# Pool-side causal masking of the attention probabilities: how the engine paces itself before each masking instruction

A Trainium2 kernel in raw Bass, reviewed for correctness before it was run.

## The reference

~~~python
import numpy as np
import jax
import jax.numpy as jnp
def _softmax(x, axis=-1):
    return jax.nn.softmax(x, axis=axis)
def _gelu(x):
    return jax.nn.gelu(x, approximate=True)
def _silu(x):
    return jax.nn.silu(x)
def _sigmoid(x):
    return jax.nn.sigmoid(x)
def _layernorm(x, axis=-1, eps=1e-05):
    m = jnp.mean(x, axis=axis, keepdims=True)
    v = jnp.var(x, axis=axis, keepdims=True)
    return (x - m) / jnp.sqrt(v + eps)
def _scatter_add(tgt, idx, src, axis=0):
    return tgt.at[idx].add(src)
def _segment_sum(src, seg, n):
    return jax.ops.segment_sum(src, seg, n)
kernel_name = 'mk_macaron_d1_jaxref_r8_bac1ad'
def setup_inputs(seed: int=0):
    np.random.seed(seed)
    _w = jnp.asarray
    def _L0_attn_setup():
        import jax, jax.numpy as jnp
        import numpy as np
        N_HEADS = 16
        EPS = 1e-06
        key = jax.random.key(seed)
        ks = jax.random.split(key, 10)
        B, T, D = (2, 256, 128)
        x = jax.random.normal(ks[0], (B, T, D), dtype=jnp.float32)
        norm_w = jnp.ones((D,), dtype=jnp.float32)
        bound = float(np.sqrt(6.0 / (D + D)))
        def lin(k):
            return jax.random.uniform(k, (D, D), dtype=jnp.float32, minval=-bound, maxval=bound)
        Wq, Wk, Wv, Wo = (lin(ks[1]), lin(ks[2]), lin(ks[3]), lin(ks[4]))
        bq = jnp.zeros((D,), dtype=jnp.float32)
        bk = jnp.zeros((D,), dtype=jnp.float32)
        bv = jnp.zeros((D,), dtype=jnp.float32)
        bo = jnp.zeros((D,), dtype=jnp.float32)
        return {'x': x, 'norm_w': norm_w, 'Wq': Wq, 'bq': bq, 'Wk': Wk, 'bk': bk, 'Wv': Wv, 'bv': bv, 'Wo': Wo, 'bo': bo}
    _L0_attn_in = _L0_attn_setup()
    def _L0_ffn_setup():
        import jax, jax.numpy as jnp
        import numpy as np
        D_MODEL = 128
        MLP_DIM = 512
        N_EXPERTS = 8
        B, T = (4, 128)
        key = jax.random.key(seed)
        ks = jax.random.split(key, 7)
        scale_in = (1.0 / D_MODEL) ** 0.5
        scale_out = (1.0 / MLP_DIM) ** 0.5
        bound_g = (1.0 / D_MODEL) ** 0.5
        w_gate = jax.random.uniform(ks[0], (D_MODEL, N_EXPERTS), minval=-bound_g, maxval=bound_g, dtype=jnp.float32)
        b_gate = jax.random.uniform(ks[1], (N_EXPERTS,), minval=-bound_g, maxval=bound_g, dtype=jnp.float32)
        W1 = jax.random.uniform(ks[2], (N_EXPERTS, D_MODEL, MLP_DIM), minval=-scale_in, maxval=scale_in, dtype=jnp.float32)
        b1 = jnp.zeros((N_EXPERTS, MLP_DIM), dtype=jnp.float32)
        W2 = jax.random.uniform(ks[3], (N_EXPERTS, MLP_DIM, D_MODEL), minval=-scale_out, maxval=scale_out, dtype=jnp.float32)
        b2 = jnp.zeros((N_EXPERTS, D_MODEL), dtype=jnp.float32)
        x = jax.random.normal(ks[4], (B, T, D_MODEL), dtype=jnp.float32)
        return {'x': x, 'w_gate': w_gate, 'b_gate': b_gate, 'W1': W1, 'b1': b1, 'W2': W2, 'b2': b2}
    _L0_ffn_in = _L0_ffn_setup()
    _d = {'L0_attn_x': _L0_attn_in['x'], 'L0_attn_norm_w': _L0_attn_in['norm_w'], 'L0_attn_Wq': _L0_attn_in['Wq'], 'L0_attn_bq': _L0_attn_in['bq'], 'L0_attn_Wk': _L0_attn_in['Wk'], 'L0_attn_bk': _L0_attn_in['bk'], 'L0_attn_Wv': _L0_attn_in['Wv'], 'L0_attn_bv': _L0_attn_in['bv'], 'L0_attn_Wo': _L0_attn_in['Wo'], 'L0_attn_bo': _L0_attn_in['bo'], 'L0_ffn_w_gate': _L0_ffn_in['w_gate'], 'L0_ffn_b_gate': _L0_ffn_in['b_gate'], 'L0_ffn_W1': _L0_ffn_in['W1'], 'L0_ffn_b1': _L0_ffn_in['b1'], 'L0_ffn_W2': _L0_ffn_in['W2'], 'L0_ffn_b2': _L0_ffn_in['b2']}
    _x0 = _d['L0_attn_x']
    _d['L0_attn_x'] = jax.random.normal(jax.random.fold_in(jax.random.key(seed), 1), (8, 256, 128), dtype=_x0.dtype)
    del _x0
    return _d
def reference(L0_attn_x, L0_attn_norm_w, L0_attn_Wq, L0_attn_bq, L0_attn_Wk, L0_attn_bk, L0_attn_Wv, L0_attn_bv, L0_attn_Wo, L0_attn_bo, L0_ffn_w_gate, L0_ffn_b_gate, L0_ffn_W1, L0_ffn_b1, L0_ffn_W2, L0_ffn_b2):
    def _L0_attn_ref(x, norm_w, Wq, bq, Wk, bk, Wv, bv, Wo, bo):
        import jax, jax.numpy as jnp
        import numpy as np
        N_HEADS = 16
        EPS = 1e-06
        B, T, D = x.shape
        H = N_HEADS
        hd = D // H
        xn = x * jax.lax.rsqrt(jnp.mean(x * x, axis=-1, keepdims=True) + EPS) * norm_w
        q = (xn @ Wq.T + bq).reshape(B, T, H, hd).transpose(0, 2, 1, 3)
        k = (xn @ Wk.T + bk).reshape(B, T, H, hd).transpose(0, 2, 1, 3)
        v = (xn @ Wv.T + bv).reshape(B, T, H, hd).transpose(0, 2, 1, 3)
        scale = 1.0 / jnp.sqrt(jnp.asarray(hd, dtype=x.dtype))
        scores = jnp.einsum('bhqd,bhkd->bhqk', q, k) * scale
        causal = jnp.triu(jnp.ones((T, T), dtype=bool), k=1)
        scores = jnp.where(causal, jnp.asarray(-jnp.inf, dtype=scores.dtype), scores)
        attn = jax.nn.softmax(scores, axis=-1)
        out = jnp.einsum('bhqk,bhkd->bhqd', attn, v)
        out = out.transpose(0, 2, 1, 3).reshape(B, T, D)
        out = out @ Wo.T + bo
        return xn + out
    def _L0_ffn_ref(x, w_gate, b_gate, W1, b1, W2, b2):
        import jax, jax.numpy as jnp
        import numpy as np
        D_MODEL = 128
        MLP_DIM = 512
        N_EXPERTS = 8
        B, T = (4, 128)
        b, t, d = x.shape
        x_flat = x.reshape(b * t, d)
        logits = x_flat @ w_gate + b_gate
        probs = jax.nn.softmax(logits, axis=-1)
        route_p = jnp.max(probs, axis=-1)
        route_idx = jnp.argmax(probs, axis=-1)
        h = jnp.einsum('nd,edm->enm', x_flat, W1) + b1[:, None, :]
        h = jax.nn.relu(h)
        y = jnp.einsum('enm,emd->end', h, W2) + b2[:, None, :]
        n = b * t
        out = y[route_idx, jnp.arange(n)] * route_p[:, None]
        return out.reshape(b, t, d)
    x = L0_attn_x
    x = x + 0.5 * _L0_ffn_ref(_layernorm(x, axis=-1), L0_ffn_w_gate, L0_ffn_b_gate, L0_ffn_W1, L0_ffn_b1, L0_ffn_W2, L0_ffn_b2)
    x = x + _L0_attn_ref(_layernorm(x, axis=-1), L0_attn_norm_w, L0_attn_Wq, L0_attn_bq, L0_attn_Wk, L0_attn_bk, L0_attn_Wv, L0_attn_bv, L0_attn_Wo, L0_attn_bo)
    x = x + 0.5 * _L0_ffn_ref(_layernorm(x, axis=-1), L0_ffn_w_gate, L0_ffn_b_gate, L0_ffn_W1, L0_ffn_b1, L0_ffn_W2, L0_ffn_b2)
    return x
_drawn_inputs = setup_inputs
def setup_inputs(seed=0):
    import zlib
    import numpy as np
    out = dict(_drawn_inputs(seed))
    spreads = {'L0_attn_norm_w': (1.0, 0.2),
     'L0_attn_bq': (0.0, 0.8),
     'L0_attn_bk': (0.0, 0.8),
     'L0_attn_bv': (0.0, 0.1),
     'L0_attn_bo': (0.0, 0.1),
     'L0_ffn_b1': (0.0, 0.8),
     'L0_ffn_b2': (0.0, 0.424)}
    factors = {'L0_ffn_b_gate': 6.653}
    for name, (base, spread) in spreads.items():
        noise = np.random.default_rng([zlib.crc32(name.encode()), seed]).standard_normal(out[name].shape)
        drawn = base * np.exp(spread * noise) if base else spread * noise
        out[name] = jnp.asarray(drawn.astype(out[name].dtype))
    for name, factor in factors.items():
        out[name] = (out[name] * factor).astype(out[name].dtype)
    return out
~~~

## The kernel before

This version passed the check below.

Parts that the change does not touch are left out, as marked.

~~~python
from contextlib import ExitStack
import numpy as np
import concourse.bass as bass
from concourse import mybir
F32 = mybir.dt.float32
BF16 = mybir.dt.bfloat16
I32 = mybir.dt.int32
U32 = mybir.dt.uint32
ALU = mybir.AluOpType
ACT = mybir.ActivationFunctionType
AX = mybir.AxisListType
P = 128
D = 128
B, T = 8, 256
NT = B * T // P
NQ = NT // 4
NE, HID = 8, 512
HC = HID // P
NS = NT + NE - 1
WCOLS = HID + HC + D
ECOLS = WCOLS + HC * D
AHEAD = 5
NOTOK = NT * P
NH, HD = 16, 8
NPAIR = NH // 2
BLK = 6
JROWS = BLK * HD
SROWS = 2 * JROWS
MROW = SROWS
KROWS = MROW + 3
LN_EPS, RMS_EPS = 1e-5, 1e-6
NEG = -1e30
SCALE = 1.0 / float(np.sqrt(np.float32(HD)))
C_ID, C_UP, C_MS, C_ONE, C_J, C_REV, C_T = 0, 128, 256, 384, 512, 528, 536
C_MHALF = C_T + NS
C_PLACE = C_MHALF + 4
C_TOK = C_PLACE + P
C_SELF = C_TOK + NT
C_END = C_SELF + NS
def constants():
    c = np.zeros((P, C_END), np.float32)
    i = np.arange(P)
    c[:, C_ID:C_ID + P] = np.eye(P)
    c[:, C_UP:C_UP + P] = i[:, None] < i[None, :]
    c[:, C_MS:C_MS + P] = np.where(i[None, :] > i[:, None], NEG, 0)
    c[:, C_ONE:C_ONE + P] = 1
    c[:, C_J:C_J + NT] = P * np.arange(NT)
    c[:, C_REV:C_REV + NE] = NE - np.arange(NE)
    c[:, C_T:C_T + NS] = np.arange(NS)
    c[:, C_MHALF:C_MHALF + 4] = -0.5
    c[:, C_PLACE:C_PLACE + P] = i
    c[:, C_TOK:C_TOK + NT] = P * np.arange(NT) + i[:, None] - NOTOK
    c[:, C_SELF:C_END] = NOTOK + P * np.arange(NS) + i[:, None]
    return c
def build(nc, x_in, wqkvo, cols_in, rows_in, w_gate, experts_in, const_in, out):
    ctx = ExitStack()
    with ctx:
        def sb(name, shape, dt=F32):
            return ctx.enter_context(nc.sbuf_tensor(name, shape, dt))
        def sem(name):
            return ctx.enter_context(nc.semaphore(name))
        def sems(name, n):
            return [sem(f"{name}{i}") for i in range(n)]
        bank = [ctx.enter_context(nc.psum_tensor(f"bank{i}", [P, 512], F32)) for i in range(8)]
        x = sb("x", [P, NT, D])
        xn = sb("xn", [P, NT, D])
        cst = sb("cst", [P, C_END])
        cb = sb("cb", [P, C_J], BF16)
        wt = sb("wt", [P, 4, D])
        cols = sb("cols", [P, 3])
        rows = sb("rows", [P, 4 * D])
        experts = sb("experts", [P, NE, ECOLS])
        wg = sb("wg", [D, NE])
        ident = cst[:, C_ID:C_ID + P]
        ident_b = cb[:, C_ID:C_ID + P]
        norm_w, bv, bo = (rows[:, i * D:(i + 1) * D] for i in range(3))
        b_gate = rows[:, 3 * D:3 * D + NE]
        st6 = sb("st6", [P, NT, 6])
        mv = sb("mv", [P, NT, 2])
        vs = sb("vs", [P, NT])
        rs = sb("rs", [P, NT])
        gT = sb("gT", [P, 2, 512])
        lg = sb("lg", [P, NT, NE])
        sh = sb("sh", [P, NT, NE])
        ex = sb("ex", [P, NT, NE])
        mx = sb("mx", [P, NT])
        den = sb("den", [P, NT])
        pr = sb("pr", [P, NT])
        oh = sb("oh", [P, NT, NE])
        pick = sb("pick", [P, NT, NE])
        best = sb("best", [P, NT])
        onehot = sb("onehot", [P, NT, NE], BF16)
        before = sb("before", [P, NE, NT])
        keep = sb("keep", [P, NE, NT])
        base = sb("base", [P, NE, NT])
        cnt = sb("cnt", [P, NE])
        gtj = sb("gtj", [P, NE, NT])
        ntl = sb("ntl", [P, NE])
        endt = sb("endt", [P, NE])
        begt = sb("begt", [P, NE])
        ones8 = sb("ones8", [P, NE])
        slotb = sb("slotb", [P, NE, NT])
        slotm = sb("slotm", [P, NT, NE])
        slotf = sb("slotf", [P, NT])
        sloti = sb("sloti", [P, NT], I32)
        tilei = sb("tilei", [P, NT], I32)
        tilef = sb("tilef", [P, NT])
        lane = sb("lane", [P, NT])
        hot_tile = sb("hot_tile", [P, NT, NS])
        hot_lane = sb("hot_lane", [P, NT, P])
        tokm = sb("tokm", [P, NT])
        tokf = sb("tokf", [P, NS])
        tok_s = sb("tok_s", [P, NS], U32)
        tok_g = sb("tok_g", [P, NS], U32)
        geq = sb("geq", [P, NS, NE])
        tef = sb("tef", [P, NS])
        te = sb("te", [P, NS], I32)
        zero = sb("zero", [P, D])
        xs_sb = sb("xs_sb", [P, 4, D])
        ew = sb("ew", [P, 4, WCOLS])
        xsT = sb("xsT", [P, 2, P])
        hT = sb("hT", [P, 2, HC, P])
        ys_sb = sb("ys_sb", [P, 4, D])
        yg = sb("yg", [P, NT, D])
        res = sb("res", [P, 4, D])
        xnT = sb("xnT", [P, 2, 4 * P])
        qkr = sb("qkr", [P, 2, 2, 4 * P])
        spl = sb("spl", [P, 2, 3, 2, 4 * P], BF16)
        v = sb("v", [P, NT, D])
        va = sb("va", [P, 2, 2, NH, 32])
        qz = [sb(f"qz{i}", [P, 2, 2, 4, T], BF16) for i in range(2)]
        ks = [sb(f"ks{i}", [P, NPAIR, T], BF16) for i in range(2)]
        mh = sb("mh", [P, 2, 2, 2, 4])
        mr = sb("mr", [P, 2, 2, 8])
        mb = sb("mb", [P, 2, 2, 3, 8], BF16)
        mT = sb("mT", [24, 2, T], BF16)
        pT = sb("pT", [P, 6, 512])
        oT = [sb(f"oT{i}", [P, 2, T]) for i in range(2)]
        rl = sb("rl", [P, 2, NPAIR, 2])
        an = sb("an", [P, 2, D])
        anT = sb("anT", [P, T])
        xn_d = nc.dram_tensor("xn_d", [NOTOK + 1, D], F32, kind="Internal").ap()
        y_d = nc.dram_tensor("y_d", [NOTOK + NS * P, D], F32, kind="Internal").ap()
        sp_d = nc.dram_tensor("sp_d", [B * 2 * BLK * P, T], BF16, kind="Internal").ap()
        x_in_s = sems("x_loaded", NQ)
        cst_s = sem("const_loaded")
        gate_s = sem("gate_loaded")
        attw_s = sem("attn_weights_loaded")
        zero_s = sem("zero_set")
        cb_s = sem("const_bf16")
        notok_s = sem("no_token_row_zeroed")
        static_s = sem("static_buffers_set")
        final_s = sems("out_written", NQ)
        ln_st = sems("ln_stats", 3)
        ln_mv = sems("ln_meanvar", 3)
        ln_vs = sems("ln_shifted_var", 3)
        ln_rs = sems("ln_scale", 3)
        ln_xn = sems("ln_normalised", 3)
        g_T = sems("gate_transposed", 2)
        g_Tc = sems("gate_transpose_copied", 2)
        g_lg = sems("gate_logits", 2)
        r_ch = sems("route_chain", 2)
        r_sh = sems("route_shifted", 2)
        r_ex = sems("route_exp", 2)
        r_oh = sems("route_onehot", 2)
        r_cnt = sems("route_counts", 2)
        r_te = sems("route_tile_experts", 2)
        r_hi = sems("route_hot_tile", 2)
        r_lo = sems("route_hot_lane", 2)
        r_inv = sems("route_inverse", 2)
        r_tok = sems("route_tokens", 2)
        xn_st = sems("xn_stored", 2)
        e_all = sem("experts_loaded")
        e_w = sems("expert_weights_copied", 2)
        e_xs = [sems(f"tile_gathered{f}_", 4) for f in range(2)]
        e_T = sems("sorted_transposed", 2)
        e_Tc = sems("sorted_transpose_copied", 2)
        e_h = sems("hidden_product", 2)
        e_ha = sems("hidden_relu_act", 2)
        e_hd = sems("hidden_relu_dve", 2)
        e_y = sems("out_product", 2)
        e_yc = sems("out_copied", 2)
        e_st = [sems(f"out_scattered{f}_", 4) for f in range(2)]
        y_ld = [sems(f"y_loaded{f}_", NQ) for f in range(2)]
        comb = sems("combined", 2)
        w_nw = sem("weights_scaled")
        q_res = sem("residual_chain")
        q_T = sem("quad_transposed")
        q_Tc = sem("quad_transpose_copied")
        q_qk = sem("quad_qk_product")
        q_v = sem("quad_v_product")
        q_vc = sem("quad_v_copied")
        q_s1 = sem("quad_split1")
        q_r = sem("quad_split1_rest")
        q_s2 = sem("quad_split2")
        q_spl = sem("quad_split3")
        q_std = sems("quad_splits_stored", NQ)
        a_va = sem("attn_v_spread")
        a_stk = [sems(f"stack_loaded{i}_", 2) for i in range(2)]
        a_s = sem("scores_q")
        a_mx = sem("scores_max")
        a_mch = sem("max_split_chain")
        a_mb = sem("max_split")
        a_mt = sem("max_transposed")
        a_mtc = sem("max_transpose_copied")
        a_m = sems("max_rows_loaded", 2)
        a_st = sem("scores_k")
        a_e = sem("exp_done")
        a_pm = sem("exp_masked")
        a_pv = sem("pv_done")
        a_ot = sem("attn_out_copied")
        a_oT = sem("attn_out_transposed")
        a_rl = sem("attn_recip")
        a_an = sem("attn_normalised")
        a_aT = sem("attn_norm_transposed")
        a_aTc = sem("attn_norm_transpose_copied")
        a_wo = sem("attn_projected")
        a_x = sem("attn_added")
        def need(eng, s, n):
            if not isinstance(n, int) or n > 0:
                eng.wait_ge(s, n)
        MM_BANK = dict(skip_group_check=True)
        block = ctx.enter_context(nc.Block())
        t_rows = BLK * P
        @block.sync
        def _(sp):
            xv = x_in.rearrange("(t p) d -> p t d", p=P)
            for q in range(NQ):
                sp.dma_start(x[:, 4 * q:4 * q + 4, :], xv[:, 4 * q:4 * q + 4, :]).then_inc(x_in_s[q], 16)
            sp.dma_start(cst[:, :], const_in).then_inc(cst_s, 16)
            sp.dma_start(wg[:, :], w_gate).then_inc(gate_s, 16)
            sp.dma_start(rows[:, :], rows_in.partition_broadcast(P)).then_inc(gate_s, 16)
            sp.dma_start(wt[:, :, :], wqkvo).then_inc(attw_s, 16)
            sp.dma_start(cols[:, :], cols_in).then_inc(attw_s, 16)
            for e in range(NE):
                sp.dma_start(experts[:, e, :], experts_in[e * P:(e + 1) * P, :]).then_inc(e_all, 16)
            sp.wait_ge(zero_s, 1)
            sp.dma_start(xn_d[NOTOK:NOTOK + 1, :], zero[0:1, :]).then_inc(notok_s, 16)
            def tok_view(dram, q):
                return dram[4 * q * P:4 * (q + 1) * P, :].rearrange("(t p) d -> p t d", p=P)
            def xn_stores(f):
                for q in range(NQ):
                    sp.wait_ge(ln_xn[2 * f], q + 1)
                    sp.dma_start(tok_view(xn_d, q), xn[:, 4 * q:4 * q + 4, :]).then_inc(xn_st[f], 16)
            def y_loads(f):
                for k in range(4):
                    sp.wait_ge(e_st[f][k], 16 * ((NS - k + 3) // 4))
                for q in range(NQ):
                    sp.dma_start(yg[:, 4 * q:4 * q + 4, :], tok_view(y_d, q)).then_inc(y_ld[f][q], 16)
            def split_stores(q):
                sp.wait_ge(q_spl, q + 1)
                for t, plan in ((0, ((0, 3, 0, 0), (3, 2, 1, 0), (5, 1, 2, 0))),
                                (1, ((0, 3, 0, 1), (3, 2, 0, 1), (5, 1, 0, 1)))):
                    for b in (2 * q, 2 * q + 1):
                        dst = sp_d[(2 * b + t) * t_rows:(2 * b + t + 1) * t_rows, :].rearrange(
                            "(c r) n -> r c n", c=BLK)
                        for c0, n, s0, step in plan:
                            src = spl[:, q % 2, s0:s0 + (n if step else 1), t, b % 2 * T:(b % 2 + 1) * T]
                            if not step:
                                src = src.broadcast_to((P, n, T))
                            sp.dma_start(dst[:, c0:c0 + n, :], src).then_inc(q_std[q], 16)
# ... lines 262 to 265 left out
                    rows_j = slice(JROWS * j, JROWS * (j + 1))
                    for t, buf in ((0, qz[k][rows_j, half, j, :, :]),
                                   (1, ks[k][rows_j, 4 * half:4 * half + 4, :])):
                        src = sp_d[bass.ds(r0 + t * t_rows, t_rows), :].rearrange("(c g r) n -> c g (r n)", c=BLK, g=4)
                        sp.dma_start(buf, src[:, 2 * half + j, :]).then_inc(a_stk[k][half], 16)
            def max_rows(b, k, half):
                sp.wait_ge(a_mtc, 2 * b + half + 1)
                sp.dma_start(qz[k][MROW:MROW + 3, half, :, :, :].rearrange("s j i n -> s (j i n)"), mT[:, half, :]
                             ).then_inc(a_m[half], 16)
            xn_stores(0)
            y_loads(0)
            sp.wait_ge(static_s, 8)
            split_stores(0)
            sp.wait_ge(q_std[0], 192)
            for b in range(2):
                for half in range(2):
                    stack_load(b, b, half)
            for q in range(1, NQ):
                split_stores(q)
            def step(b, bh, k, half, more):
                if half == 0:
                    max_rows(b, k, 1)
                elif more >= 1:
                    max_rows(b + 1, 1 - k, 0)
                if more >= 2:
                    stack_load(b + 2, k, half)
            max_rows(0, 0, 0)
            for q in range(1, NQ):
                sp.wait_ge(q_std[q], 192)
            for half in range(2):
                step(0, 0, 0, half, 2)
            with sp.Fori(0, 2) as i:
                for half in range(2):
                    step(2 * i + 1, i, 1, half, 2)
                for half in range(2):
                    step(2 * i + 2, i + 1, 0, half, 2)
            for b, more in ((5, 2), (6, 1), (7, 0)):
                for half in range(2):
                    step(b, b // 2, b % 2, half, more)
            xn_stores(1)
            y_loads(1)
            ov = out.rearrange("(t p) d -> p t d", p=P)
            for q in range(NQ):
                sp.wait_ge(comb[1], q + 1)
                sp.dma_start(ov[:, 4 * q:4 * q + 4, :], x[:, 4 * q:4 * q + 4, :]).then_inc(final_s[q], 16)
            for q in range(NQ):
                sp.wait_ge(final_s[q], 16)
        @block.gpsimd
        def _(pool):
            pool.memset(zero[:, :], 0.0).then_inc(zero_s, 1)
            def ln_scale(n, q):
                tiles = slice(4 * q, 4 * q + 4)
                mul, add = (1.0 + RMS_EPS, RMS_EPS * LN_EPS) if n == 1 else (1.0, LN_EPS)
                pool.wait_ge(ln_mv[n], q + 1)
                pool.tensor_scalar(vs[:, tiles], mv[:, tiles, 1], mul, add, ALU.mult, ALU.add
                                   ).then_inc(ln_vs[n], 1)
                pool.wait_ge(ln_vs[n], q + 1)
                pool.tensor_tensor(rs[:, tiles], vs[:, tiles], cst[:, C_MHALF:C_MHALF + 4], ALU.pow
                                   ).then_inc(ln_rs[n], 1)
            def expert_tiles(f):
                def gather(t):
                    need(pool, e_T[f], t - 3)
                    pool.indirect_dma_start(xs_sb[:, t % 4, :], None, xn_d[:, :],
                                            bass.IndirectOffsetOnAxis(ap=tok_g[:, t:t + 1], axis=0)
                                            ).then_inc(e_xs[f][t % 4], 16)
                def scatter(t):
                    pool.wait_ge(e_yc[f], t + 1)
                    pool.indirect_dma_start(y_d[:, :], bass.IndirectOffsetOnAxis(ap=tok_s[:, t:t + 1], axis=0),
                                            ys_sb[:, t % 4, :], None).then_inc(e_st[f][t % 4], 16)
                pool.wait_ge(xn_st[f], 16 * NQ)
                if f == 0:
                    pool.wait_ge(notok_s, 16)
                pool.wait_ge(r_tok[f], 2)
                for t in range(AHEAD):
                    gather(t)
                for t in range(NS):
                    if t + AHEAD < NS:
                        gather(t + AHEAD)
                    scatter(t)
            pool.wait_ge(cst_s, 16)
            for q in range(NQ):
                ln_scale(0, q)
            for k in range(2):
                pool.memset(qz[k][:, :, :, :, :], 0.0).then_inc(static_s, 1)
                pool.memset(ks[k][:, :, :], 0.0).then_inc(static_s, 1)
            pool.memset(va[:, :, :, :, :], 0.0).then_inc(static_s, 1)
            pool.wait_ge(static_s, 5)
            for k in range(2):
                pool.memset(ks[k][96:128, :, :], -1.0).then_inc(static_s, 1)
                pool.wait_ge(static_s, 6 + k)
            pool.memset(va[:, :, :, :, HD:HD + 1], 1.0).then_inc(static_s, 1)
            expert_tiles(0)
            def residual(q):
                tiles = slice(4 * q, 4 * q + 4)
                bc = lambda row: row.unsqueeze(1).broadcast_to((P, 4, D))
                pool.wait_ge(ln_xn[1], q + 1)
                if q > 0:
                    pool.wait_ge(q_res, 3 * q)
                pool.tensor_tensor(res[:, :, :], xn[:, tiles, :], bc(norm_w), ALU.mult).then_inc(q_res, 1)
                pool.wait_ge(q_res, 3 * q + 1)
                pool.tensor_tensor(res[:, :, :], res[:, :, :], bc(bo), ALU.add).then_inc(q_res, 1)
                pool.wait_ge(q_res, 3 * q + 2)
                pool.tensor_tensor(x[:, tiles, :], x[:, tiles, :], res[:, :, :], ALU.add).then_inc(q_res, 1)
            ln_scale(1, 0)
            for q in range(1, NQ):
                ln_scale(1, q)
                residual(q - 1)
            residual(NQ - 1)
            def max_split(b, half):
                n = 2 * b + half
                pool.wait_ge(a_mx, 6 * n + 6)
                need(pool, a_mt, n - 1)
                z_ = zero[:, 0:16].rearrange("p (q h) -> p q h", q=2)
                m_, r_, s_ = mh[:, half, :, :, :].rearrange("p q j h -> p q (j h)"), mr[:, half, :, :], mb[:, half, :, :, :]
                pool.tensor_tensor(s_[:, :, 0, :], m_, z_, ALU.add).then_inc(a_mch, 1)
                pool.wait_ge(a_mch, 4 * n + 1)
                pool.tensor_tensor(r_, m_, s_[:, :, 0, :], ALU.subtract).then_inc(a_mch, 1)
                pool.wait_ge(a_mch, 4 * n + 2)
                pool.tensor_tensor(s_[:, :, 1, :], r_, z_, ALU.add).then_inc(a_mch, 1)
                pool.wait_ge(a_mch, 4 * n + 3)
                pool.tensor_tensor(r_, r_, s_[:, :, 1, :], ALU.subtract).then_inc(a_mch, 1)
                pool.wait_ge(a_mch, 4 * n + 4)
                pool.tensor_tensor(s_[:, :, 2, :], r_, z_, ALU.add).then_inc(a_mb, 1)
            def mask(b, half, pp, late):
                pool.wait_ge(a_e, 12 * b + 6 * half + 3 * pp + 2 + late)
                pool.wait_ge(static_s, 8)
                if late:
                    p_ = pT[:, 3 * pp + 2, :].rearrange("p (h n) -> p h n", h=4)
                else:
                    p_ = pT[:, 3 * pp:3 * pp + 2, :].rearrange("p u (j n) -> p (u j) n", j=2)[:, :, 0:P]
                pool.affine_select(out=p_, in_=p_, pattern=[[0, 4], [1, P]], compare_op=ALU.is_ge, fill=0.0,
                                   base=0, channel_multiplier=-1).then_inc(a_pm, 1)
            def step(b, half, more=True):
                if half == 0:
                    max_split(b, 1)
                elif more:
                    max_split(b + 1, 0)
                for n in range(4):
                    mask(b, half, n // 2, n % 2)
                    if not more and half == 0 and n < NQ - 1:
                        ln_scale(2, n)
            max_split(0, 0)
            for half in range(2):
                step(0, half)
            with pool.Fori(0, 3) as i:
                for k in range(2):
                    for half in range(2):
                        step(2 * i + 1 + k, half)
            for half in range(2):
                step(7, half, more=False)
            ln_scale(2, NQ - 1)
            expert_tiles(1)
        @block.scalar
        def _(act):
            def gate_copies(f):
                for q in range(NQ):
                    act.wait_ge(g_T[f], q + 1)
                    if q >= 2:
                        act.wait_ge(g_lg[f], q - 1)
                    act.copy(gT[:, q % 2, :], bank[q % 2][:, :]).then_inc(g_Tc[f], 1)
                act.wait_ge(r_sh[f], 1)
                act.activation(ex[:, :, :], sh[:, :, :], ACT.Exp).then_inc(r_ex[f], 1)
            def expert_tiles(f):
                def copy_T(t, par):
                    act.wait_ge(e_T[f], t + 1)
                    need(act, e_h[f], t - 1)
                    act.copy(xsT[:, par, :], bank[par][:, 0:P]).then_inc(e_Tc[f], 1)
                def relu(t, par, k):
                    act.wait_ge(e_h[f], t + 1)
                    need(act, e_y[f], t - 1)
                    for c in range(2):
                        mm = act.activation(hT[:, par, c, :], bank[2 + 2 * par][:, c * P:(c + 1) * P], ACT.Relu,
                                            bias=ew[:, k, HID + c:HID + c + 1])
                    mm.then_inc(e_ha[f], 1)
                def step(t, k, do_T=True, do_h=True):
                    if do_T:
                        copy_T(t + 2, k % 2)
                    if do_h:
                        relu(t + 1, (k + 1) % 2, (k + 1) % 4)
                copy_T(0, 0)
                copy_T(1, 1)
                relu(0, 0, 0)
                for k in range(4):
                    step(k, k)
                with act.Fori(1, NS // 4) as i:
                    for k in range(4):
                        step(4 * i + k, k)
                for t in range(NS // 4 * 4, NS):
                    step(t, t % 4, do_T=t + 2 < NS, do_h=t + 1 < NS)
            gate_copies(0)
            expert_tiles(0)
            act.wait_ge(attw_s, 32)
            def quad(q):
                par = q % 2
                act.wait_ge(q_T, q + 1)
                need(act, q_v, q - 1)
                act.copy(xnT[:, par, :], bank[par][:, :]).then_inc(q_Tc, 1)
                act.wait_ge(q_qk, q + 1)
                if q >= 2:
                    act.wait_ge(q_std[q - 2], 192)
                for t in range(2):
                    mm = act.activation(spl[:, par, 0, t, :], bank[2 + 2 * par + t][:, :], ACT.Identity,
                                        bias=cols[:, t:t + 1])
                mm.then_inc(q_s1, 1)
                act.wait_ge(q_r, q + 1)
                act.copy(spl[:, par, 1, :, :], qkr[:, par, :, :]).then_inc(q_s2, 1)
            for q in range(NQ):
                quad(q)
            def exp_unit(b, half, u):
                n = 12 * b + 6 * half + u
                act.wait_ge(a_st, n + 1)
                need(act, a_pv, 4 * (2 * b + half - 1) + (1, 1, 2, 3, 3, 4)[u]
                     if not isinstance(b, int) or 2 * b + half > 0 else 0)
                act.activation(pT[:, u, :], bank[2 + u % 2][:, :], ACT.Exp, scale=SCALE
                               ).then_inc(a_e, 1)
            def max_copy(b, half):
                act.wait_ge(a_mt, 2 * b + half + 1)
                need(act, a_m[half], 16 * b)
                act.copy(mT[:, half, :], bank[6][0:24, 0:P].bitcast(BF16)).then_inc(a_mtc, 1)
            def out_copy(b, half):
                act.wait_ge(a_pv, 4 * (2 * b + half) + 4)
                need(act, a_oT, 2 * b)
                act.copy(oT[half][:, :, :], bank[4 + half][:, :].rearrange("p (g n) -> p g n", g=2)
                         ).then_inc(a_ot, 1)
            def step(b, half, more, first=False):
                for u in range(6):
                    exp_unit(b, half, u)
                    if u == 2:
                        if half == 0:
                            max_copy(b, 1)
                        elif more:
                            max_copy(b + 1, 0)
                    if u == 3 and not (first and half == 0):
                        out_copy(b if half else b - 1, 1 - half)
                    if u == 3 and half == 1 and not first:
                        act.wait_ge(a_aT, b)
                        act.copy(anT[:, :], bank[7][:, 0:T]).then_inc(a_aTc, 1)
            max_copy(0, 0)
            for half in range(2):
                step(0, half, True, first=True)
            with act.Fori(0, 3) as i:
                for k in range(2):
                    for half in range(2):
                        step(2 * i + 1 + k, half, True)
            for half in range(2):
                step(7, half, False)
            out_copy(7, 1)
            act.wait_ge(a_aT, B)
            act.copy(anT[:, :], bank[7][:, 0:T]).then_inc(a_aTc, 1)
            gate_copies(1)
            expert_tiles(1)
        @block.vector
        def _(dve):
# ... lines 519 to 549 left out
            def route(f):
                for q in range(NQ):
                    dve.wait_ge(g_lg[f], q + 1)
                    i1 = dve.tensor_tensor(lg[:, 4 * q:4 * q + 4, :],
                                           bank[2 + q][:, 0:4 * NE].rearrange("p (t e) -> p t e", t=4),
                                           b_gate.unsqueeze(1).broadcast_to((P, 4, NE)), ALU.add)
                n = [0]
                def chain(ins):
# ... lines 558 to 571 left out
                dve.wait_ge(r_ex[f], 1)
                chain(dve.tensor_reduce(den[:, :], ex[:, :, :], AX.X, ALU.add))
                chain(dve.reciprocal(mx[:, :], den[:, :]))
                chain(dve.tensor_scalar(pr[:, :], mx[:, :], 0.5, None, ALU.mult))
# ... lines 576 to 579 left out
                chain(dve.tensor_tensor_scan(base[:, :, :].rearrange("p e t -> p (e t)"),
                                             keep[:, :, :].rearrange("p e t -> p (e t)"),
                                             before[:, :, :].rearrange("p e t -> p (e t)"),
                                             0.0, ALU.mult, ALU.add))
                chain(dve.tensor_tensor(cnt[:, :], base[:, :, NT - 1], total[:, :, NT - 1], ALU.add))
                chain(dve.tensor_tensor(gtj[:, :, :], cnt[:, :].unsqueeze(2).broadcast_to((P, NE, NT)),
                                        cst[:, C_J:C_J + NT].unsqueeze(1).broadcast_to((P, NE, NT)), ALU.is_gt))
                chain(dve.tensor_reduce(ntl[:, :], gtj[:, :, :], AX.X, ALU.add))
                chain(dve.tensor_tensor_scan(endt[:, :], ones8[:, :], ntl[:, :], 0.0, ALU.mult, ALU.add))
                chain(dve.tensor_tensor(begt[:, :], endt[:, :], ntl[:, :], ALU.subtract))
                chain(dve.scalar_tensor_tensor(slotb[:, :, :], begt[:, :].unsqueeze(2).broadcast_to((P, NE, NT)),
                                               float(P), base[:, :, :], ALU.mult, ALU.add))
                chain(dve.tensor_tensor(slotm[:, :, :], inside,
                                        slotb[:, :, :].rearrange("p e t -> p t e"), ALU.add))
                chain(dve.tensor_tensor(slotm[:, :, :], slotm[:, :, :], onehot[:, :, :], ALU.mult))
                chain(dve.tensor_reduce(slotf[:, :], slotm[:, :, :], AX.X, ALU.add))
                chain(dve.tensor_copy(sloti[:, :], slotf[:, :]))
                chain(dve.tensor_scalar(tilei[:, :], sloti[:, :], 7, None, ALU.logical_shift_right))
                chain(dve.tensor_copy(tilef[:, :], tilei[:, :]))
                chain(dve.scalar_tensor_tensor(lane[:, :], tilef[:, :], -float(P), slotf[:, :], ALU.mult, ALU.add))
                chain(dve.tensor_tensor(tokm[:, :], cst[:, C_TOK:C_TOK + NT], slotf[:, :], ALU.subtract))
                chain(dve.tensor_tensor(hot_tile[:, :, :], tilef[:, :].unsqueeze(2).broadcast_to((P, NT, NS)),
# ... lines 602 to 610 left out
                chain(dve.tensor_tensor(geq[:, :, :], cst[:, C_T:C_T + NS].unsqueeze(2).broadcast_to((P, NS, NE)),
                                        endt[:, :].unsqueeze(1).broadcast_to((P, NS, NE)), ALU.is_ge))
                chain(dve.tensor_reduce(tef[:, :], geq[:, :, :], AX.X, ALU.add))
                dve.tensor_scalar(te[:, :], tef[:, :], float(NE - 1), None, ALU.min).then_inc(r_te[f], 1)
                dve.wait_ge(r_inv[f], 1)
                chain(dve.tensor_tensor(tokf[:, :], bank[7][:, 0:NS], cst[:, C_SELF:C_END], ALU.add))
                dve.tensor_scalar(tok_g[:, :], tokf[:, :], float(NOTOK), None, ALU.min).then_inc(r_tok[f], 1)
                dve.tensor_copy(tok_s[:, :], tokf[:, :]).then_inc(r_tok[f], 1)
            def expert_tiles(f):
                def relu(t, par, k):
                    dve.wait_ge(e_h[f], t + 1)
                    need(dve, e_y[f], t - 1)
                    for c in range(2, HC):
                        i1 = dve.tensor_scalar(hT[:, par, c, :], bank[3 + 2 * par][:, (c - 2) * P:(c - 1) * P],
                                               ew[:, k, HID + c:HID + c + 1], 0.0,
                                               ALU.add, ALU.max)
                    i1.then_inc(e_hd[f], 1)
                def weights(t, k):
# ... lines 629 to 632 left out
                def out_copy(t, i, k):
                    dve.wait_ge(e_y[f], t + 1)
                    need(dve, e_st[f][k], 16 * i)
                    dve.tensor_tensor(ys_sb[:, k, :], bank[6 + k % 2][:, 0:D], ew[:, k, HID + HC:WCOLS], ALU.add
                                      ).then_inc(e_yc[f], 1)
                def step(t, i, k, do_w=True, do_h=True):
# ... lines 639 to 656 left out
            def combine(f, q):
                dve.wait_ge(y_ld[f][q], 16)
                for t in range(4 * q, 4 * q + 4):
                    i1 = dve.scalar_tensor_tensor(x[:, t, :], yg[:, t, :], pr[:, t:t + 1], x[:, t, :],
                                                  ALU.mult, ALU.add)
                i1.then_inc(comb[f], 1)
            layernorm(0)
# ... lines 664 to 668 left out
            def quad_rest(q):
                par = q % 2
                dve.wait_ge(q_v, q + 1)
                dve.tensor_tensor(v[:, 4 * q:4 * q + 4, :], bank[6 + par][:, :].rearrange("p (t d) -> p t d", t=4),
                                  bv.unsqueeze(1).broadcast_to((P, 4, D)), ALU.add).then_inc(q_vc, 1)
                dve.wait_ge(q_s1, q + 1)
                need(dve, q_spl, q - 1)
                for t in range(2):
                    i1 = dve.scalar_tensor_tensor(qkr[:, par, t, :], bank[2 + 2 * par + t][:, :], cols[:, t:t + 1],
                                                  spl[:, par, 0, t, :], ALU.add, ALU.subtract)
                i1.then_inc(q_r, 1)
            def quad_split3(q):
# ... lines 681 to 717 left out
            def add_out(b):
                dve.wait_ge(a_wo, b + 1)
                dve.tensor_tensor(x[:, bass.ds(2 * b, 2), :],
                                  bank[7][:, 0:2 * D].rearrange("p (t d) -> p t d", t=2),
                                  x[:, bass.ds(2 * b, 2), :], ALU.add).then_inc(a_x, 1)
            def step(b, k, half, more, first=False):
                for u in range(6):
# ... lines 725 to 728 left out
                    if not first:
# ... lines 730 to 733 left out
                        if half == 1 and u == 5:
                            add_out(b - 1)
            dve.wait_ge(static_s, 8)
            dve.wait_ge(q_vc, NQ)
            v_spread(0, 0)
# ... lines 739 to 769 left out
        def _(pe):
# ... lines 771 to 802 left out
            def expert_tiles(f):
                def turn(t, i, k):
                    pe.wait_ge(e_xs[f][k], 16 * (i + 1))
                    need(pe, e_Tc[f], t - 1)
# ... lines 807 to 825 left out
                def step(t, i, k, do_T=True, do_h=True):
                    if do_T:
                        turn(t + 2, i + (k + 2) // 4, (k + 2) % 4)
                    if do_h:
                        hidden(t + 1, i + (k + 1) // 4, (k + 1) % 4)
                    output(t, k)
                turn(0, 0, 0)
                turn(1, 0, 1)
                hidden(0, 0, 0)
                for k in range(4):
# ... lines 836 to 1004 left out
_INS = ["x", "wqkvo", "cols", "rows", "w_gate", "experts", "const"]
def kernel(L0_attn_x, L0_attn_norm_w, L0_attn_Wq, L0_attn_bq, L0_attn_Wk, L0_attn_bk, L0_attn_Wv, L0_attn_bv,
# ... lines 1007 to 1027 left out
    args = [nc.dram_tensor(n, a.shape, mybir.dt.from_np(a.dtype), kind="ExternalInput").ap()
            for n, a in arrays.items()]
    out = nc.dram_tensor("out_0", (B * T, D), F32, kind="ExternalOutput").ap()
# ... lines 1031 to 1034 left out
~~~

## The change

The masking step on the Pool engine waits until ScalarE has written the exponentials of a score unit, then zeroes the non-causal part of `pT` in place. The wait on `static_s`, which the start-up memsets satisfied long before, is removed. In its place the Pool engine runs a one-column add of two zeros into a new scratch tensor, `turn`, so that a cheap arithmetic instruction stands between the semaphore wait and the `affine_select`. The values of the masked probabilities are meant to stay as they were.

~~~diff
--- before.py
+++ after.py
@@ -132,8 +132,9 @@
         ks = [sb(f"ks{i}", [P, NPAIR, T], BF16) for i in range(2)]
         mh = sb("mh", [P, 2, 2, 2, 4])
         mr = sb("mr", [P, 2, 2, 8])
         mb = sb("mb", [P, 2, 2, 3, 8], BF16)
+        turn = sb("turn", [P, 1])
         mT = sb("mT", [24, 2, T], BF16)
         pT = sb("pT", [P, 6, 512])
         oT = [sb(f"oT{i}", [P, 2, T]) for i in range(2)]
         rl = sb("rl", [P, 2, NPAIR, 2])
@@ -387,9 +388,9 @@
                 pool.wait_ge(a_mch, 4 * n + 4)
                 pool.tensor_tensor(s_[:, :, 2, :], r_, z_, ALU.add).then_inc(a_mb, 1)
             def mask(b, half, pp, late):
                 pool.wait_ge(a_e, 12 * b + 6 * half + 3 * pp + 2 + late)
-                pool.wait_ge(static_s, 8)
+                pool.tensor_tensor(turn[:, 0:1], zero[:, 0:1], zero[:, 0:1], ALU.add)
                 if late:
                     p_ = pT[:, 3 * pp + 2, :].rearrange("p (h n) -> p h n", h=4)
                 else:
                     p_ = pT[:, 3 * pp:3 * pp + 2, :].rearrange("p u (j n) -> p (u j) n", j=2)[:, :, 0:P]
~~~

## The check

The check is the build for the chip, then a run in the instruction-level simulator with its race detector on. The run must end, and the outputs must be finite and agree with the reference within bounds. The ways it can end:

A. it passes
B. a data race: two accesses to the same memory (SBUF, PSUM or DRAM) that nothing orders, a PSUM bank conflict among them
C. a semaphore race: a wait that different increments can meet, or an increment or clear that is not ordered with a wait and can change what the wait sees
D. deadlock or hang: instructions wait on each other for ever, whether the build finds the cycle, the simulator stops, or the run times out
E. NaN or inf turns up in an output or on the way
F. wrong values: finite, but they differ from the reference by more than the check allows
G. a read of memory that was never written or still holds another tile's data, or an access out of bounds
H. the build refuses the kernel: no space, an operand or instruction that the hardware rules do not allow, or a check of the builder such as low-precision accumulation
I. the chip stops the program with an error

## The review, before the run

**What the removed wait ordered.** `static_s` reaches 8 from Pool alone: five zero memsets, two `ks[k][96:128]` memsets and the ones column of `va`. SP waits `sp.wait_ge(static_s, 8)` before any stack load, and VectorE waits `dve.wait_ge(static_s, 8)` before `v_spread`. The first `a_e` depends on `a_st`, which needs stacks that SP loaded after `static_s` 8. Pool therefore still learns that all eight memsets are done when it passes its `a_e` wait. Dropping the line loses no visible ordering on `va`, `ks` or `qz`.

**`pT`, ScalarE to Pool to TensorE.** `pool.wait_ge(a_e, 12 * b + 6 * half + 3 * pp + 2 + late)` stays first. At b=0, half=0 the four thresholds are 2, 3, 5 and 6, which match units 0-1, 2, 3-4 and 5. If the wait is carried by the new add, the select still comes behind it in Pool's in-order queue. `a_pm` still gets one increment per mask, so its counts are unchanged in the peeled steps and in `Fori(0, 3)`. ScalarE's rewrite of `pT` is still held by `a_pv`.

**`zero`, read by the add.** It is set once by `pool.memset(zero[:, :], 0.0).then_inc(zero_s, 1)`. SP waits `zero_s` before the DMA that raises `notok_s`, and Pool waits `notok_s` in `expert_tiles(0)`. The read is initialised and ordered. Two reads of the same column do not conflict.

**`turn`, the new buffer.** Every mask writes the same 128 words: 4 masks per half, 8 per batch, 64 in all. The add has no `then_inc`, and no wait names an earlier add.

The only indirect route is through the select behind it: `a_pm`, then TensorE, `a_pv`, a later ScalarE exponential, and `a_e`. Take the first two masks of half h. Mask 0 waits for unit 1 and mask 1 for unit 2. Unit 2's exponential waits only for `a_pv` of the previous half, and nothing in that chain depends on mask 0 of this half. When both units are ready, Pool issues add 1 with no proof that add 0 has landed, except at b=7, half=0, where the waits of `ln_scale` stand between the masks. The same holds between masks 2 and 3.

Both writers are on one engine, so the question is whether program order suffices. The Trainium skill's GPSIMD reference says consecutive Pool instructions are no barrier between the eight cores. Here each core rewrites only its own 16 partitions with the same zero, so the value is harmless on silicon.

The detector may be stricter. The passing code orders every visible same-engine reuse by semaphore:
- `pool.wait_ge(static_s, 5)` precedes the overwrites of `ks` and `va`.
- `pool.wait_ge(q_res, 3 * q)` precedes the rewrite of `res`, which only an earlier Pool instruction still reads.
- `need(dve, q_spl, q - 1)` precedes the rewrite of `qkr`.

Those look like waits the detector asked for. By that standard the writes to `turn` are an unordered write pair.

**Safe by inspection.**
- Space: 4 bytes per partition on roughly 195 KB of SBUF.
- Naming: TensorE's `def turn(t, i, k)` is local to its own `expert_tiles`, so Pool's closure reaches the tensor.
- Operands: fp32 `[128, 1]`, all in SBUF, same start partition, an operation Pool already uses.
- Numerics: `turn` is never read, so no output can change and no NaN can arise.
- Deadlock: one wait fewer and no new one.

**Least trusted place.** The `tensor_tensor` into `turn[:, 0:1]`, repeated with neither an increment nor a wait. The open point is whether the detector accepts same-engine program order for two writes. If it does, the version passes.

Chances: A 0.42, B 0.50, C 0.01, D 0.02, E 0.005, F 0.01, G 0.01, H 0.02, I 0.005.

Forecast: B

## The result

The version failed with a data race.

~~~text
RaceCondition: Single-core race (core 0)
WRITE(turn) without proper synchronization with prior op WRITE(turn) which is Pool instruction #99, but this WRITE is only synchronized with Pool instructions through #97.
Prior Instruction I-645 :  PL TensorTensor wait:S[exp_done]>=2 out=[dt.float32@turn_set:[[1, 128], [1, 1]]] in=[dt.float32@zero_set:[[128, 128], [1, 1]], dt.float32@zero_set:[[128, 128], [1, 1]]] op=AluOpType.add 
Current Instruction I-648 :  PL TensorTensor wait:S[exp_done]>=3 out=[dt.float32@turn_set:[[1, 128], [1, 1]]] in=[dt.float32@zero_set:[[128, 128], [1, 1]], dt.float32@zero_set:[[128, 128], [1, 1]]] op=AluOpType.add 
~~~

## The repair

A later version passed the same check. Against the failing version:

~~~diff
--- before.py
+++ after.py
@@ -127,19 +127,19 @@
         qkr = sb("qkr", [P, 2, 2, 4 * P])
         spl = sb("spl", [P, 2, 3, 2, 4 * P], BF16)
         v = sb("v", [P, NT, D])
         va = sb("va", [P, 2, 2, NH, 32])
         qz = [sb(f"qz{i}", [P, 2, 2, 4, T], BF16) for i in range(2)]
         ks = [sb(f"ks{i}", [P, NPAIR, T], BF16) for i in range(2)]
         mh = sb("mh", [P, 2, 2, 2, 4])
         mr = sb("mr", [P, 2, 2, 8])
         mb = sb("mb", [P, 2, 2, 3, 8], BF16)
-        turn = sb("turn", [P, 1])
+        turn = sb("turn", [P, 4])
         mT = sb("mT", [24, 2, T], BF16)
         pT = sb("pT", [P, 6, 512])
         oT = [sb(f"oT{i}", [P, 2, T]) for i in range(2)]
         rl = sb("rl", [P, 2, NPAIR, 2])
         an = sb("an", [P, 2, D])
         anT = sb("anT", [P, T])
         xn_d = nc.dram_tensor("xn_d", [NOTOK + 1, D], F32, kind="Internal").ap()
         y_d = nc.dram_tensor("y_d", [NOTOK + NS * P, D], F32, kind="Internal").ap()
         sp_d = nc.dram_tensor("sp_d", [B * 2 * BLK * P, T], BF16, kind="Internal").ap()
@@ -383,19 +383,21 @@
                 pool.tensor_tensor(r_, m_, s_[:, :, 0, :], ALU.subtract).then_inc(a_mch, 1)
                 pool.wait_ge(a_mch, 4 * n + 2)
                 pool.tensor_tensor(s_[:, :, 1, :], r_, z_, ALU.add).then_inc(a_mch, 1)
                 pool.wait_ge(a_mch, 4 * n + 3)
                 pool.tensor_tensor(r_, r_, s_[:, :, 1, :], ALU.subtract).then_inc(a_mch, 1)
                 pool.wait_ge(a_mch, 4 * n + 4)
                 pool.tensor_tensor(s_[:, :, 2, :], r_, z_, ALU.add).then_inc(a_mb, 1)
             def mask(b, half, pp, late):
                 pool.wait_ge(a_e, 12 * b + 6 * half + 3 * pp + 2 + late)
-                pool.tensor_tensor(turn[:, 0:1], zero[:, 0:1], zero[:, 0:1], ALU.add)
+                n = 2 * pp + late
+                need(pool, a_pm, 8 * b + 4 * half + n - 3)
+                pool.tensor_tensor(turn[:, n:n + 1], zero[:, 0:1], zero[:, 0:1], ALU.add)
                 if late:
                     p_ = pT[:, 3 * pp + 2, :].rearrange("p (h n) -> p h n", h=4)
                 else:
                     p_ = pT[:, 3 * pp:3 * pp + 2, :].rearrange("p u (j n) -> p (u j) n", j=2)[:, :, 0:P]
                 pool.affine_select(out=p_, in_=p_, pattern=[[0, 4], [1, P]], compare_op=ALU.is_ge, fill=0.0,
                                    base=0, channel_multiplier=-1).then_inc(a_pm, 1)
             def step(b, half, more=True):
                 if half == 0:
                     max_split(b, 1)
~~~

## Which parts matter

Each of these was run through the same check:

- only the part of the repair at lines 136 to 136 (from `turn = sb("turn", [P, 1])`) of the failing version: failed with a data race, as before
- only the part of the repair at lines 392 to 392 (from `pool.tensor_tensor(turn[:, 0:1], zero[:, 0:1], zero[:, 0:1], ALU.add)`) of the failing version: was refused by the build ("IndexError: slice (Some(1), Some(2), None) for dimension 1 is out of range [0, 1] for [128, 1] /   line 314, in build: @block.gpsimd /   line 412, in _: step(0, half)")

## Why

**The fault.** The changed line is `pool.tensor_tensor(turn[:, 0:1], zero[:, 0:1], zero[:, 0:1], ALU.add)` inside `mask`. Every call writes the same column of `turn`, which is declared `[P, 1]`. The add carries no `then_inc`. The only wait for it inside `mask` is on `a_e`, which ScalarE increments, and between the first two masks that wait does not show Pool that the previous add has finished.

**How the message comes about.** The two instructions wait for `exp_done` at 2 and 3. The expression `12 * b + 6 * half + 3 * pp + 2 + late` gives 2 for b=0, half=0, pp=0, late=0, and 3 with late=1. They are therefore the first two masks of the peeled `step(0, 0)`.

That step first calls `max_split(0, 1)`, where n is 1. Its last wait is `pool.wait_ge(a_mch, 4 * n + 4)`, a wait for 8, which its fourth arithmetic instruction satisfies. The fifth instruction increments `a_mb`, and Pool does not wait on that here. The first add follows.

If Pool's instructions are numbered consecutively, the fourth is #97, the fifth #98 and the add #99. That matches "only synchronized with Pool instructions through #97". The second add then waits for `a_e` at 3. Unit 2's exponential in this half has no `a_pv` wait, since the threshold there is 0, so it brings back no news of the first mask. The detector does not count Pool's program order as ordering for two writes to the same bytes, and it reports WRITE against WRITE.

**The repair.** It gives each of the four masks of a half its own column, with `n = 2 * pp + late` and `turn = sb("turn", [P, 4])`. The first two masks now write columns 0 and 1, so the reported pair no longer overlaps.

A column is written again four masks later, and `need(pool, a_pm, 8 * b + 4 * half + n - 3)` covers that reuse. With masks counted from 0, mask m waits for m-3 increments of `a_pm`, one per `affine_select`. So the select of mask m-4 has completed, and the add of mask m-4 stands before that select in Pool's queue. For example, at b=0, half=1, n=0 the wait is for 1, the select behind the first add.

The wait cannot block for ever. The last mask waits for 60, and 63 selects precede it on the same engine. In the first half of batch 0 the thresholds are -3 to 0, so `need` emits nothing.

**What the part runs decide.** Widening `turn` alone still raced, because the add still wrote column 0. The lines in `mask` alone were refused with an IndexError, because column 1 does not exist in a one-column tensor. Both hunks are needed as written.

The runs do not separate the new wait from the new columns. Four columns without the `need` line were not run. Much of the reuse looks ordered without it: `max_split` runs before the masks of every half but the last, and its `a_mch` waits are met by Pool instructions issued after all earlier adds, the kind of wait that gave the "through #97" in the message. A chain from select to TensorE to `a_pv` to the next half's exponentials might cover the rest, but the TensorE lines are left out. One column with a wait for the immediately preceding select was not run either.

**Cure or silence.** The repair puts the reported writes on different bytes and places a wait before each reuse, so the unordered pair is gone rather than hidden. No data was at stake, because `turn` is never read. The version before the change has neither the scratch write nor the race, and it passed. Deleting the add without restoring the `static_s` wait was not run. Nothing in the failure points at the removed `static_s` wait.

## On a chip

Probably no harm on a chip. The Trainium skill's GPSIMD Engine Reference says each core works on its own 16 partitions and starts the next instruction once its share of the last is finished, so no core writes another's part of `turn`; the code adds that every write is the same 0 + 0 and that nothing reads it. This rests on that page and the code, not on a chip run.

## The review in hindsight

The forecast was right, and so was the place: the repeated add into `turn[:, 0:1]` "with neither an increment nor a wait". The deciding step was following the first two masks to "Pool issues add 1 with no proof that add 0 has landed". The tool named exactly that pair.

The weak point is that the rule was left nearly even, 0.50 against 0.42, as "whether the detector accepts same-engine program order for two writes". The review's own first example was firmer evidence than that weight suggests. `pool.wait_ge(static_s, 5)` stands between Pool memsets that write overlapping bytes of `ks` and `va`, the same engine writing twice, and the line has no visible purpose if program order were enough. Of the other two examples, `res` across quads guards a write against an earlier read, and the lines that increment `q_spl` for `qkr` are left out, so they are weaker parallels than the text makes them.

The claim that nothing behind unit 2 depends on mask 0 also passes through `a_st`, whose producer is in lines left out; the run bears it out. "The only indirect route" is too strong across halves, where the `a_mch` waits of `max_split` are another, but none of them lies between the two masks that raced.

## What to carry to other kernels

When a filler or pacing instruction is added to hand-synchronised code, treat its output as a real buffer: each repeat is a second write, and this race detector wants a wait or an explicit drain between two Pool writes to the same bytes even though one engine issues both in order and even if nobody reads the bytes. Give the scratch as many columns as there are writes in flight, and before reusing a column check for a wait that proves its last writer complete: the writer's own increment, or, as in this repair, that of a later compute instruction in the same engine's queue (a later DMA or an instruction on another engine does not by itself prove it). Widening the buffer without changing the index leaves the race as it was.
